# A change to a kernel

A Trainium2 kernel in raw Bass. Each change is traced through the code before it is run; then its result is given, and at the end why.

## The inputs

The reference program's inputs, by name, type and shape:

~~~text
L0_attn_a_x: float32 [2, 1024, 128]
L0_attn_a_Wq: float32 [128, 128]
L0_attn_a_Wk: float32 [128, 128]
L0_attn_a_Wv: float32 [128, 128]
L0_attn_a_Wo: float32 [128, 128]
L0_attn_b_fwd_a_logit: float32 [128]
L0_attn_b_fwd_Wx: float32 [128, 128]
L0_attn_b_fwd_bx: float32 [128]
L0_attn_b_fwd_Wgx: float32 [128, 128]
L0_attn_b_fwd_bgx: float32 [128]
L0_attn_b_fwd_Wga: float32 [128, 128]
L0_attn_b_fwd_bga: float32 [128]
L0_attn_b_fwd_Wo: float32 [128, 128]
L0_attn_b_fwd_bo: float32 [128]
L0_attn_b_bwd_a_logit: float32 [128]
L0_attn_b_bwd_Wx: float32 [128, 128]
L0_attn_b_bwd_bx: float32 [128]
L0_attn_b_bwd_Wgx: float32 [128, 128]
L0_attn_b_bwd_bgx: float32 [128]
L0_attn_b_bwd_Wga: float32 [128, 128]
L0_attn_b_bwd_bga: float32 [128]
L0_attn_b_bwd_Wo: float32 [128, 128]
L0_attn_b_bwd_bo: float32 [128]
L0_attn_b_ld_W: float32 [128, 128]
L0_attn_b_ld_b: float32 [128]
L0_ffn_weight: float32 [128, 128]
L0_ffn_alpha: float32 [1]
L0_ffn_bias: float32 [128]
L1_attn_a_Wq: float32 [128, 128]
L1_attn_a_Wk: float32 [128, 128]
L1_attn_a_Wv: float32 [128, 128]
L1_attn_a_Wo: float32 [128, 128]
L1_attn_a_bo: float32 [128]
L1_attn_b_W_query: float32 [16, 128, 8]
L1_attn_b_W_key: float32 [16, 128, 8]
L1_attn_b_W_val: float32 [16, 128, 8]
L1_attn_b_W_out: float32 [16, 8, 128]
L1_ffn_Wg: float32 [128, 8]
L1_ffn_We: float32 [128, 128]
L1_ffn_be: float32 [128]
~~~

## The kernel

This version passes the check below. Parts that the changes do not touch are left out, as marked.

~~~python
from contextlib import ExitStack
import numpy as np
import concourse.bass as bass
from concourse import mybir
ALU = mybir.AluOpType
ACT = mybir.ActivationFunctionType
AX = mybir.AxisListType
F32 = mybir.dt.float32
BF16 = mybir.dt.bfloat16
F16 = mybir.dt.float16
P = 128
B, S = 2, 1024
N = B * S
NC = N // 512
NT = N // P
H, D = 16, 8
# ... lines 17 to 21 left out
WT = -(-S // QT)
# ... lines 23 to 28 left out
UNITS = B * H
KT = S // P
# ... lines 31 to 45 left out
WG = ((0, 4), (4, 4), (8, 3))
OW = 3 * QT
W_NAMES = ["wq0", "wk0", "wv0", "wo0", "f_x", "f_gx", "f_ga", "f_o", "b_x", "b_gx", "b_ga", "b_o", "ld",
# ... lines 49 to 53 left out
def build(nc, xT, weights, biases, wg, out, stages=8):
    with ExitStack() as ctx:
        def sb(name, shape, dt=F32):
            return ctx.enter_context(nc.sbuf_tensor(name, shape, dt))
        def sem(name):
            return ctx.enter_context(nc.semaphore(name))
        qw_dram = nc.dram_tensor("qw_dram", (4 * D, H, B * QW), BF16).ap()
        kw_dram = nc.dram_tensor("kw_dram", (4 * D, H, B * KW), BF16).ap()
        mw_dram = nc.dram_tensor("mw_dram", (UNITS, 32, P), BF16).ap()
        ow_dram = nc.dram_tensor("ow_dram", (B, H, 32, 4 * OW), F32).ap()
# ... lines 64 to 70 left out
        def bk(i):
            return wide[:, i, :] if i < 6 else bank[i - 6][:, :]
# ... lines 73 to 75 left out
        xp = sb("xp", [P, B, PADW])
        W = sb("W", [P, len(W_NAMES), P])
        bias = sb("bias", [P, len(B_NAMES)])
        wgs = sb("wgs", [P, E])
        ident = sb("ident", [P, P])
        identb = sb("identb", [P, P], BF16)
        ones = sb("ones", [P, P])
# ... lines 83 to 88 stand in the diff
        maskk = sb("maskk", [P, WT, QT], BF16)
        hmask = sb("hmask", [P, H])
        hmaskT = sb("hmaskT", [H, H, D + 1])
        rowsel = sb("rowsel", [P, P])
        mrow = sb("mrow", [P, 512])
        mtmp = sb("mtmp", [P, 512])
# ... lines 95 to 102 left out
        V = sb("V", [P, B * WT, H, D + 1])
        aT = sq
# ... lines 105 to 108 left out
        o = PAIRS * B * KW // 2
# ... lines 110 to 116 left out
        partf = [[blocks(t, 3 * S // 2 * i, S) for i in range(2)] for t in (scr, xcsq)]
# ... lines 118 to 122 left out
        KQs = sb("KQs", [P, PAIRS * B * QW], BF16)
# ... lines 124 to 129 left out
        onesb = sb("onesb", [P // 2, PAIRS * B * KW // 64], BF16)
        sel = sb("sel", [4 * H, 4, P])
        selw = sb("selw", [P, 8, P])
        denw = sb("denw", [P, B, P])
        q0f = sb("q0f", [P, B, 3])
        q0m = sb("q0m", [P, B, 3, H], BF16)
        s0 = [t[0:H, o - KW:o].rearrange("p (t k) -> p t k", t=WT) for t, o in ((scr, 6496), (xcsq, 2 * N))]
        s0s = sb("s0s", [H, B, 4])
        s0t = sb("s0t", [P, B, WT, H])
        o0 = sb("o0", [H, B, H, D + 1])
        o0s = sb("o0s", [H, B, D + 1])
        z0 = sb("z0", [H, B, H, D])
        q0x = sb("q0x", [H, B, 3])
        q0o = sb("q0o", [P, B])
# ... lines 144 to 146 left out
        tall = scr[:, 5 * S:5 * S + 256].rearrange("p (t j) -> p t j", j=32)
        parts = scr[:, 5 * S + 256:5 * S + 384].bitcast(BF16)
        rows = scr[:, 5 * S + 384:5 * S + 512].bitcast(BF16)
        quarter = scr[:, 5 * S + 512:5 * S + 768].bitcast(BF16).rearrange("p (g c) -> p g c", g=4)
        mgb = scr[:, 4 * S:5 * S]
# ... lines 152 to 168 left out
        x_new = sem("x_new")
# ... lines 170 to 184 left out
        ws_ready, ws_exp = sem("ws_ready"), sem("ws_exp")
        wv_done = sem("wv_done")
        w_den, w_in, w_rden = sem("w_den"), sem("w_in"), sem("w_rden")
# ... lines 188 to 196 left out
        pv_done, pv_evac = sem("pv_done"), sem("pv_evac")
# ... lines 198 to 201 left out
        rb_mm = sem("rb_mm")
        g0 = sem("g0")
        g0v = sem("g0v")
        g0a = sem("g0a")
        at_out, o_mm = sem("at_out"), sem("o_mm")
# ... lines 207 to 217 left out
        def w(name):
            return W[:, WI[name], :]
        def bcol(name):
            return bias[:, BI[name]:BI[name] + 1]
        def xch(t, c):
            return t[:, 512 * c:512 * c + 512]
# ... lines 224 to 310 left out
        def _(sp):
            for c in range(NC):
                sp.dma_start(xch(x, c), xT[:, 512 * c:512 * c + 512]).then_inc(x_loaded, 16)
# ... lines 314 to 331 left out
            def windowed_attention():
                def store(b, k):
                    sp.wait_ge(part3, 2 * len(WG) * b + len(WG) * (2 - k))
# ... lines 335 to 353 left out
                def heads_out(u):
                    b, p, r, h = place_w(u)
                    sp.wait_ge(pv_evac, u + 1)
                    sp.dma_start(ow_dram[b, h, :, :].rearrange("r (c q) -> c r q", c=4),
                                 ow[:, u % 4, :]).then_inc(o_out[u % 4], 16)
                def batch_in(b):
                    for j in range(4):
                        sp.wait_ge(o_out[j], 16 * H * (b + 1) // 4)
                    sp.dma_start(denw[:, b, :], ow_dram[b, :, D, 0:S].rearrange("h (g q) -> h g q", g=8)).then_inc(w_den, 16)
                    sp.dma_start(aT[:, S * b:S * b + S], ow_dram[b, :, 0:D, 0:S]).then_inc(w_in, 16)
                for k in (1, 0):
                    store(0, k)
                load_group(0)
                load_group(1)
                sp.wait_ge(win_const, 1)
                for u in range(AHEAD_W - 1):
                    turned(u, mw_dram[u, :, :])
                    if u:
# ... lines 372 to 375 left out
                for u in range(UNITS):
                    if u + AHEAD_W - 1 < UNITS:
                        turned(u + AHEAD_W - 1, mw_dram[u + AHEAD_W - 1, :, :])
                    if u + AHEAD_W - 2 < UNITS:
# ... lines 380 to 388 left out
                heads_out(UNITS - 2)
                heads_out(UNITS - 1)
                batch_in(1)
            def store_full(k, b, j, parts):
                dst = (qf_dram if k else kf_dram)[j * D:j * D + D, :, S * b:S * b + S].rearrange("d h c -> h d c")
                sp.dma_start(dst, parts[k][:, STORED[k][j], :]).then_inc(part_out[k], 16)
            def full_attentions():
                def load_group(g):
                    b, p0 = g // GROUPS, g % GROUPS * 2
                    for odd in range(2):
                        for k, (t, dram) in enumerate(((kop, kf_dram), (qop, qf_dram))):
                            rows_in(t[:, p0:p0 + 2, S * b:S * b + S], 64 * odd, k,
                                    dram[:, 2 * p0 + odd:2 * p0 + 4:2, S * b:S * b + S], op_in[2 * g + odd])
                def shift(i):
                    s, j = UNITS + i, UNITS + i // 2
                    b, y, p, r, h = place(i)
                    sp.wait_ge(nm_out[j % 4], 16 * (j // 4 + 1))
                    at, o = S * b + 512 * y, 8 * (i % 2)
                    sp.dma_start(qop[r + KR:r + KR + 2, p, at:at + 512],
                                 m_dram[i // 2, o:o + 8, :].rearrange("(a c) q -> a (c q)", a=2)).then_inc(nm_in[s % 8], 16)
                def pair(i):
                    turned(UNITS + i // 2, m_dram[i // 2, :, :])
                    shift(i)
                    shift(i + 1)
                def heads_out(i):
                    s = UNITS + i
                    sp.wait_ge(pv_evac, s + 1)
                    sp.dma_start(o_dram[i // H, i % H, :, :, :].rearrange("r c q -> c r q"), of[:, s % 4, :]).then_inc(o_out[s % 4], 16)
                def block_in(blk):
                    for j in range(4):
                        sp.wait_ge(o_out[j], 16 * (UNITS + H * (blk + 1)) // 4)
                    sp.dma_start(denf[:, blk % 4, :], o_dram[blk, :, D, :, :].rearrange("h c q -> c h q")).then_inc(o_den, 16)
                    at = 512 * (blk % 4)
                    sp.dma_start(aT[:, at:at + 512], o_dram[blk, :, 0:D, :, :].rearrange("h r c q -> h r (c q)")).then_inc(o_in[blk % 4], 16)
# ... lines 423 to 425 left out
                def sums_spread(blk):
# ... lines 427 to 430 left out
                    sp.dma_start(xc[:, at:at + 512], d_dram[blk, :, :, :].rearrange("h c q -> h (c q)").unsqueeze(1)
# ... lines 432 to 492 left out
        def _(pool):
# ... lines 494 to 561 left out
            def add_means(t):
                pool.wait_ge(mt_evac, t + 1)
                pool.tensor_tensor(mrow[:, :], mrow[:, :], mtmp[:, :], ALU.add).then_inc(mt_add, 1)
            if nst > 0:
                for u in range(UNITS):
                    pool.wait_ge(wx_read, len(WG) * (u + 1))
                    split_shift(u, nmw[0:QT, u % 4, :], QT, u, 0)
            def recurrent():
                pool.wait_ge(xn_ready, NC * 3)
                for c in range(NC):
                    pool.tensor_tensor(xch(x, c), xch(x, c), xn(c), ALU.add).then_inc(r_sum, 1)
                for n in range(2 * NC):
                    pool.wait_ge(r_decay, n + 1)
                    a = rb[:, 1, 512 * n:512 * n + 512]
                    pool.tensor_tensor(rc[:, 512 * n:512 * n + 512], a, a, ALU.mult).then_inc(r_square, 1)
                for i, (d, c) in enumerate(ORDER):
                    if c >= 2:
# ... lines 579 to 582 left out
                        pool.tensor_tensor(g, g, rc[:, 512 * n:512 * n + 512], ALU.mult).then_inc(r_drive, 1)
            pool.wait_ge(pv_evac, UNITS)
# ... lines 585 to 605 left out
            def chain(r, name):
                if name in ("div0", "div1"):
# ... lines 608 to 610 left out
                    pool.tensor_tensor(xch(aT, c), xch(aT, c), xch(xc, c), ALU.mult).then_inc(c_div, 1)
                if name in ("square1", "square2") and r != LAST:
                    pool.wait_ge(mx_read, m_index[r, "mean" + name[-1]] + 1)
                    for c in RUN_CHUNKS[r]:
                        pool.tensor_tensor(xch(sq, c), xch(xc, c), xch(xc, c), ALU.mult).then_inc(c_square, 1)
# ... lines 616 to 626 left out
                if name == "add" and r != LAST:
                    pool.wait_ge(mx_read, m_index[r, "gate"] + 1)
                    for c in RUN_CHUNKS[r]:
                        pool.tensor_tensor(xch(x, c), xch(x, c), xch(xc, c), ALU.add).then_inc(c_x, 1)
# ... lines 631 to 650 left out
        def _(pe):
            def mm(o, l, r, start=True, stop=True, **kw):
                return nc.tensor.matmul(o, l, r, start=start, stop=stop, **kw)
            def track(c, i, chunk):
                for g in range(4):
                    ins = mm(bk(TRACK)[32 * g:32 * g + 32, P * c:P * c + P], wmean[:, i:i + 1].broadcast_to((P, 32)),
                             chunk[:, P * g:P * g + P])
                if c == NC - 1:
                    ins.then_inc(mt_mm, 1)
            def layernorm(k, tracked, after=None):
                def mean(c):
                    if k == 0:
                        pe.wait_ge(x_loaded, 16 * (c + 1))
                    else:
                        pe.wait_ge(x_new, NC * (k - 1) + c + 1)
# ... lines 666 to 672 left out
                    mm(bk(MEAN[c % 2]), meanw[:, :], xch(x, c)).then_inc(ln_mean, 1)
# ... lines 674 to 707 left out
            def ternary():
                pe.wait_ge(tw, 1)
                pe.wait_ge(pv_evac, 7)
# ... lines 711 to 772 left out
            def zero_values():
                pe.wait_ge(g0v, 4)
# ... lines 775 to 780 left out
            def zero_column():
                pe.wait_ge(g0v, 14)
# ... lines 783 to 786 left out
            def keep_busy(count, o):
                cols = maskk[:, :, :].rearrange("p t k -> p (t k)")[:, 0:512]
                for _ in range(count):
                    mm(o, identb[:, :], cols)
            def windowed_attention():
# ... lines 792 to 812 left out
                def mask_scores(u, g):
# ... lines 814 to 820 left out
                    if n >= 3:
                        pe.wait_ge(ws_exp, n - 2)
                    mm(bk(3 + g)[:, 0:k * QT], identb[:, :], maskk[:, t:t + k, :].rearrange("p t k -> p (t k)"))
                def scores(u, g, y):
# ... lines 825 to 829 left out
                    if y == t + WG[g][1] - 1:
                        ins.then_inc(ws_ready, 1)
                def values(u):
                    b, p, r, h = place_w(u)
                    pe.wait_ge(ws_exp, len(WG) * (u + 1))
                    if u == 0:
                        pe.wait_ge(g0v, 4)
                    if u == 1:
                        pe.wait_ge(g0v, 6)
                    if u == 5:
                        pe.wait_ge(g0v, 15)
# ... lines 841 to 843 left out
                    if u >= 2:
                        pe.wait_ge(pv_evac, u - 1)
# ... lines 846 to 853 left out
                pe.wait_ge(g0v, 1)
                zero_scores(0)
                keep_busy(8, bk(7))
                for u in range(AHEAD_W):
                    for g, (t, k) in enumerate(WG):
# ... lines 859 to 861 left out
                        keep_busy(1, bk(7))
# ... lines 863 to 867 left out
                for u in range(UNITS):
                    ahead = u + AHEAD_W < UNITS
                    if u == 4:
                        zero_column()
                    if u % 6 == 3:
                        pe.wait_ge(pv_evac, u - 1)
                        keep_busy(12, bk(6 + u % 2))
                    for g, (t, k) in enumerate(WG):
# ... lines 876 to 886 left out
                values(UNITS - 1)
            def spread_means():
                pe.wait_ge(xn_ready, NC * 5)
                pe.wait_ge(mt_add, 4)
                for c in range(NC):
                    for g in range(4):
                        ins = mm(bk(g)[:, P * c:P * c + P], rowsel[32 * g:32 * g + 32, :],
                                 mrow[32 * g:32 * g + 32, P * c:P * c + P])
# ... lines 895 to 901 stand in the diff
                    return 2 * (n % 2)
                def score_entry(n):
                    if n >= 3:
                        pe.wait_ge(sc_exp, n - 2)
                    return bk(4 + n % 3)
                def maximum(i, c, half):
# ... lines 908 to 914 left out
                    q0 = S * b + 512 * y + P * c
                    k0 = S * b + 512 * half
# ... lines 917 to 919 left out
                def scores(i, t):
                    b, y, p, r, h = place(i)
                    if t == 0:
                        pe.wait_ge(nm_in[(UNITS + i) % 8], 16 * ((UNITS + i) // 8 + 1))
                    q0, k0 = S * b + 512 * y, S * b + P * t
                    mm(score_entry(s_index[i, t]), kop[r:r + KR + 2, p, k0:k0 + P],
                       qop[r:r + KR + 2, p, q0:q0 + 512]).then_inc(sc_ready, 1)
                def values(i, t):
# ... lines 928 to 930 left out
                    if t == 0:
                        pe.wait_ge(pv_evac, UNITS + i)
# ... lines 933 to 945 left out
                def fill(r, count):
                    if r == LAST:
                        keep_busy(count, bk(7))
                def chain(r, name):
# ... lines 950 to 960 left out
                    if name == "wo":
# ... lines 962 to 964 left out
                        for j, c in enumerate(chunks):
                            if r != LAST:
                                pe.wait_ge(c_div, 4 * (layer - 1) + c + 1)
                            ins = mm(wide[:, k + j, :], w("wo%d" % layer), xch(aT, c))
                    if name in ("mean1", "mean2"):
# ... lines 970 to 972 left out
                        for j, c in enumerate(chunks):
                            if name == "mean2":
                                pe.wait_ge(c_x, summed(r) + j + 1)
                            ins = mm(wide[:, k + j, :], meanw[:, :], xch(x, c))
# ... lines 977 to 984 left out
                    if name == "logits":
                        fill(r, FILL["logits"])
                        pe.wait_ge(mx_read, m_index[r, "norm1"] + 1)
                        for g in range(4):
                            ins = mm(wide[32 * g:32 * g + E, k, 0:32 * tiles], wgs[:, :],
                                     columns(xp[:, b, HALF:HALF + S], t0 % KT, tiles, g))
# ... lines 991 to 1012 left out
                for i in range(AHEAD):
                    for c in range(4):
                        for half in range(2):
                            maximum(i, c, half)
                        keep_busy(2, bk(7))
# ... lines 1018 to 1020 left out
                for tick in range(END):
# ... lines 1022 to 1027 left out
                    if tick == 4 * ALL_SLOTS:
                        for t in range(KT - LAG, KT):
                            values(ALL_SLOTS - 1, t)
                        pe.wait_ge(pv_evac, UNITS + ALL_SLOTS)
                    for r, name in steps_at(tick):
                        chain(r, name)
                    if LAG <= 2 * tick < KT * ALL_SLOTS:
                        for k in (2 * tick - LAG, 2 * tick + 1 - LAG):
                            values(k // KT, k % KT)
# ... lines 1037 to 1056 stand in the diff
                pe.wait_ge(xn_ready, NC * (1 + 2 * k) + c + 1)
                mm(bk(4 + c), tern[:, :], xn(c)).then_inc(f_mm, 1)
                if c == NC - 1:
                    for j in range(NC):
                        track(j, 2, xn(j))
            def recurrent_in(d, c):
# ... lines 1063 to 1067 left out
            def recurrent():
# ... lines 1069 to 1091 left out
                keep_busy(24, bk(7))
                outs(0, 0)
                keep_busy(5, bk(7))
                outs(1, 0)
                keep_busy(4, bk(7))
# ... lines 1097 to 1101 left out
                for c in range(NC):
                    track(c, 1, rb[:, 0, 512 * c:512 * c + 512])
# ... lines 1104 to 1116 left out
                if stage == 4:
                    layernorm(stage, stage)
                    spread_means()
                    project_full(1)
                    full_attentions()
        @block.scalar
# ... lines 1123 to 1128 stand in the diff
                        act.wait_ge(ln_cent, NC * MEANS[k] + c + 1)
                    else:
                        act.wait_ge(x_new, NC * (k - 1) + c + 1)
                    fn(xch(sq, c), xch(x, c), ACT.Square).then_inc(ln_sq, 1)
                def root(c):
                    act.wait_ge(ln_var, NC * k + c + 1)
                    fn(ln_std_s[:, P * c:P * c + P], bk(4 + c % 2)[:, 0:P], ACT.Sqrt, bias=epsc[:, 0:1]).then_inc(ln_std, 1)
                def keep_means():
                    act.wait_ge(mt_mm, tracked + 1)
# ... lines 1138 to 1145 stand in the diff
                    root(1)
                    square(3)
                    keep_means()
                else:
                    keep_means()
                    root(0)
# ... lines 1152 to 1156 left out
            def project_window():
                act.wait_ge(xn_ready, NC)
                for b in range(B):
                    act.copy(xwin[b][:, :, P - 1:P],
                             xp[:, b, HALF:HALF + 1].unsqueeze(1).broadcast_to((P, WT, 1))).then_inc(win_first, 1)
                def second(m, r, o):
                    act.wait_ge(residue, m + 1)
                    fn(o, r, ACT.Copy).then_inc(part2, 1)
                before = None
                m = 0
                for n, (kind, b, _, cols, at) in enumerate(chunks()):
                    src = bk(n % CBUF)[:, 0:cols]
                    act.wait_ge(proj_mm, n + 1)
                    if kind == "v":
                        fn(V[:, at:at + cols // P, :, 0:D], src.rearrange("p (t h d) -> p t h d", h=H, d=D),
                           ACT.Copy).then_inc(part_v, 1)
                    else:
                        k = int(kind == "q")
                        o = (partk, partq)[k][b][:, :, at:at + cols]
                        fn(o[:, 0, :], src, ACT.Copy).then_inc(part1, 1)
# ... lines 1177 to 1182 left out
            def project_full(layer):
                def second(k, c, m):
                    act.wait_ge(fp_res, m + 1)
                    fn(partf[c // 2][k][:, 1, 512 * (c % 2):512 * (c % 2) + 512], res[:, m % 3, :],
                       ACT.Copy).then_inc(fp_second, 1)
                before = None
                for n, (kind, c, m) in enumerate(halves(layer), 3 * NC * (layer - 1)):
                    act.wait_ge(fp_mm, n + 1)
                    src = bk(4 + n % CBUF)
                    if kind == "v":
                        fn(V[:, 4 * c:4 * c + 4, :, 0:D], src.rearrange("p (t h d) -> p t h d", h=H, d=D),
                           ACT.Copy).then_inc(fp_v, 1)
                    else:
                        k = int(kind == "q")
                        fn(partf[c // 2][k][:, 0, 512 * (c % 2):512 * (c % 2) + 512], src,
                           ACT.Copy).then_inc(fp_first, 1)
                    if before:
# ... lines 1200 to 1205 stand in the diff
                    for t in range(0, WT, 5):
                        k = min(5, WT - t)
                        n = min(k * QT, S - t * QT)
                        src = bk(3 + t // 5)[0:H, 0:n]
                        dst = s0[b][:, t:t + k, HALF:HALF + QT] if n == k * QT else s0[b][:, t, HALF:HALF + n]
                        if n == k * QT:
                            src = src.rearrange("p (t k) -> p t k", k=QT)
                        ins = fn(dst, src, ACT.Exp, bias=s0s[:, b, 1:2], scale=SCALE)
                    ins.then_inc(g0a, 1)
            def windowed_attention():
                for k in range(2):
                    act.wait_ge(partw_out[k], 64)
                def weights(u, g):
                    n = len(WG) * u + g
                    t, k = WG[g]
# ... lines 1221 to 1223 left out
                    fn(ptw[:, u % 4, QT * t:QT * (t + k)], bk(3 + g)[:, 0:k * QT], ACT.Exp,
                       scale=SCALE).then_inc(ws_exp, 1)
                def values_out(u):
# ... lines 1227 to 1229 left out
                    fn(ow[:, u % 4, :], bk(6 + u % 2)[:, 0:OW], ACT.Copy).then_inc(pv_evac, 1)
                for u in range(UNITS):
                    for g in range(len(WG)):
# ... lines 1233 to 1235 left out
                values_out(UNITS - 1)
            def full_attentions():
                def weights(i, t):
# ... lines 1239 to 1243 left out
                    fn(ptf[:, n % PTS, :], bk(4 + e % 3), ACT.Exp, scale=SCALE).then_inc(sc_exp, 1)
                def values_out(i):
                    s = UNITS + i
                    act.wait_ge(pv_done, KT * (i + 1))
                    act.wait_ge(o_out[s % 4], 16 * (s // 4))
                    fn(of[:, s % 4, :], bk(7)[:, 0:P], ACT.Copy).then_inc(pv_evac, 1)
                def chain(r, name):
                    chunks = RUN_CHUNKS[r]
                    ts = slice(4 * chunks[0], 4 * chunks[-1] + 4)
                    if name == "square1" and r == LAST:
                        act.wait_ge(mx_read, m_index[r, "mean1"] + 1)
                        for c in chunks:
                            fn(xch(sq, c), xch(xc, c), ACT.Square).then_inc(c_square, 1)
                    if name == "exp":
                        act.wait_ge(mx_read, m_index[r, "logits"] + 1)
                        v = me[:, ts, :]
                        fn(v, v, ACT.Exp).then_inc(c_exp, 1)
                    if name in ("we0", "we1"):
# ... lines 1262 to 1265 left out
                        fn(mgb[:, 512 * j:512 * j + 512], bk(4 + e % 3), ACT.Identity, bias=bcol("be")).then_inc(sc_exp, 1)
                    if name in ("k0", "k1", "q0", "q1"):
# ... lines 1268 to 1271 left out
                        fn(partf[0][k][:, 0, 512 * j:512 * j + 512], wide[:, 2 * (n % 2), :],
# ... lines 1273 to 1289 left out
            def recurrent():
                def states(d, c):
                    act.wait_ge(r_u_mm, NC * d + c + 1)
                    fn(rg[:, 1 + d, 512 * c:512 * c + 512], bk(4 + c), ACT.Identity, bias=bcol("fb"[d] + "_bx")).then_inc(r_u, 1)
# ... lines 1294 to 1299 left out
                for c in range(NC):
                    act.wait_ge(xn_ready, NC * 2 + c + 1)
                    fn(rg[:, 0, 512 * c:512 * c + 512], xn(c), ACT.Gelu_apprx_tanh).then_inc(r_gelu, 1)
                fn(eas[:, 0:1], bcol("f_a"), ACT.Sigmoid).then_inc(ea_ready, 1)
                fn(eas[:, 1:2], bcol("b_a"), ACT.Sigmoid).then_inc(ea_ready, 1)
# ... lines 1305 to 1311 left out
                for d, c in ORDER:
# ... lines 1313 to 1315 left out
                    fn(v, v, ACT.Sqrt, scale=-1.0, bias=ones[:, 0:1]).then_inc(r_root, 1)
# ... lines 1317 to 1334 left out
        def _(dve):
            def tt(o, a, b, op):
                return nc.vector.tensor_tensor(o, a, b, op)
            def layernorm(k):
                def centre(c):
                    dve.wait_ge(ln_mean, NC * MEANS[k] + c + 1)
                    tt(xch(x, c), xch(x, c), bk(MEAN[c % 2]), ALU.subtract).then_inc(ln_cent, 1)
                def rstd(c):
                    dve.wait_ge(ln_std, NC * k + c + 1)
                    nc.vector.reciprocal(ln_rstd_s[:, P * c:P * c + P], ln_std_s[:, P * c:P * c + P]).then_inc(ln_rstd, 1)
                def normalise(c):
                    dve.wait_ge(ln_b, NC * k + c + 1)
                    tt(quarters(xn(c)), quarters(xch(x, c)), wide[:, 0:4, P * c:P * c + P], ALU.mult).then_inc(xn_ready, 1)
# ... lines 1348 to 1353 left out
            def centre_weights():
                for i, name in enumerate(CENTRED + ("tern",)):
# ... lines 1356 to 1358 left out
                    nc.vector.tensor_reduce(wsum[:, i:i + 1], v, AX.X, ALU.add).then_inc(w_sum, 1)
                dve.wait_ge(w_sum, 3)
                nc.vector.tensor_scalar(wmean[:, :], wsum[:, :], 1.0 / P, None, ALU.mult).then_inc(w_scaled, 1)
# ... lines 1362 to 1365 left out
            def centre_biases():
# ... lines 1367 to 1371 left out
                tt(b, b, m, ALU.subtract).then_inc(b_centred, 1)
                dve.wait_ge(b_centred, 1)
                tt(bmean[:, :], bmean[:, :], bk(6)[:, 409:410], ALU.add).then_inc(b_sum, 1)
# ... lines 1375 to 1377 left out
            def ternary():
                dve.wait_ge(tw_sum, 1)
                nc.vector.tensor_scalar(ts_[:, 1:2], bk(6)[:, 400:401], 1.0 / (P * P), 0.7,
                                        ALU.mult, ALU.mult).then_inc(tw, 1)
                dve.wait_ge(tw, 2)
                nc.vector.tensor_scalar(ts_[:, 2:3], ts_[:, 1:2], -1.0, None, ALU.mult).then_inc(tw, 1)
                dve.wait_ge(tw, 3)
                nc.vector.tensor_scalar(tg[:, 0, :], w("tern"), ts_[:, 1:2], bcol("alpha"), ALU.is_gt, ALU.mult)
                nc.vector.tensor_scalar(tg[:, 1, :], w("tern"), ts_[:, 2:3], bcol("alpha"), ALU.is_lt,
                                        ALU.mult).then_inc(tw, 1)
                dve.wait_ge(tw, 4)
                tt(tern[:, :], tg[:, 0, :], tg[:, 1, :], ALU.subtract).then_inc(tw, 1)
            def project_window():
# ... lines 1391 to 1398 left out
                def third(m, r, o, k):
                    dve.wait_ge(part2, m + 1)
                    tt(o[:, 2, :], r, o[:, 1, :], ALU.subtract).then_inc(part3, 1)
                before = None
                m = 0
                for n, (kind, b, _, cols, at) in enumerate(chunks()):
                    if kind == "v" and b == 0 and at == 0:
                        windows(1)
                    if kind != "v":
# ... lines 1408 to 1412 left out
                        tt(r, bk(n % CBUF)[:, 0:cols], o[:, 0, :], ALU.subtract).then_inc(residue, 1)
# ... lines 1414 to 1419 left out
            def project_full(layer):
                def third(k, c, m):
                    dve.wait_ge(fp_second, m + 1)
                    o = partf[c // 2][k][:, :, 512 * (c % 2):512 * (c % 2) + 512]
                    tt(o[:, 2, :], res[:, m % 3, :], o[:, 1, :], ALU.subtract).then_inc(fp_third, 1)
# ... lines 1425 to 1437 left out
            def zero_heads():
# ... lines 1439 to 1447 left out
                ins.then_inc(g0v, 1)
            def zero_maximum(b):
# ... lines 1450 to 1458 left out
                nc.vector.tensor_scalar(s0s[:, b, 1:2], s0s[:, b, 0:1], -SCALE, None, ALU.mult).then_inc(g0v, 1)
            def zero_turned():
                dve.wait_ge(g0, 3)
                nc.vector.tensor_copy(s0t[:, :, :, :].rearrange("p b t h -> p (b t h)"),
                                      bk(6)[:, 0:B * WT * H]).then_inc(g0v, 1)
            def zero_divide():
                dve.wait_ge(g0, 4)
                k = 6
                for b in range(B):
                    tt(o0[:, b, :, :], bk(7)[0:H, 160 * b:160 * b + H * (D + 1)].rearrange("p (h d) -> p h d", h=H),
                       hmaskT[:, :, :], ALU.mult).then_inc(g0v, 1)
                dve.wait_ge(g0v, 6)
                for b in range(B):
                    nc.vector.tensor_reduce(o0s[:, b, :], o0[:, b, :, :].rearrange("p h d -> p d h"), AX.X,
                                            ALU.add).then_inc(g0v, 1)
                    dve.wait_ge(g0v, k + 1)
                    nc.vector.reciprocal(s0s[:, b, 2:3], o0s[:, b, D:D + 1]).then_inc(g0v, 1)
                    dve.wait_ge(g0v, k + 2)
                    nc.vector.tensor_scalar(o0s[:, b, 0:D], o0s[:, b, 0:D], s0s[:, b, 2:3], None,
                                            ALU.mult).then_inc(g0v, 1)
                    dve.wait_ge(g0v, k + 3)
                    tt(z0[:, b, :, :], hmaskT[:, :, 0:D], o0s[:, b, 0:D].unsqueeze(1).broadcast_to((H, H, D)),
                       ALU.mult).then_inc(g0v, 1)
                    k += 4
            def zero_out():
                dve.wait_ge(g0, 5)
                dve.wait_ge(pv_evac, 4)
                nc.vector.tensor_copy(q0o[:, :], bk(7)[:, 400:400 + B]).then_inc(g0v, 1)
# ... lines 1487 to 1491 left out
            def windowed_attention():
                def maximum(u, g):
                    t, k = WG[g]
                    dve.wait_ge(wx_ready, len(WG) * u + g + 1)
# ... lines 1496 to 1498 left out
                def reciprocal(b):
                    dve.wait_ge(w_den, 16 * (b + 1))
                    nc.vector.reciprocal(denw[:, b, :], denw[:, b, :]).then_inc(w_rden, 1)
                zero_maximum(0)
                for u in range(UNITS):
                    for g in range(len(WG)):
# ... lines 1505 to 1517 left out
                        zero_maximum(1)
                    if u == 3:
                        zero_turned()
                    if u == AHEAD_W:
                        zero_divide()
# ... lines 1523 to 1529 stand in the diff
                for c in range(NC):
                    v = quarters(xch(x, c))
                    nc.vector.scalar_tensor_tensor(v, wide[:, 0:4, P * c:P * c + P], bmean[:, 0:1], v, ALU.add,
                                                   ALU.add).then_inc(x_out, 1)
            def full_attentions():
# ... lines 1535 to 1546 left out
                def reciprocal(blk):
                    dve.wait_ge(o_den, 16 * (blk + 1))
                    v = denf[:, blk % 4, :]
                    if blk < 4:
                        d(nc.vector.tensor_scalar(v, v, DEN_EPS, None, ALU.add))
                    nc.vector.reciprocal(rdenf[:, blk % 4, :], v).then_inc(o_rden, 1)
                def chain(r, name):
# ... lines 1554 to 1573 left out
                    def wide8(t):
                        return t.unsqueeze(2).broadcast_to((P, tiles, E))
                    shifted, hot = me[:, ts, :], mw[:, ts, :]
                    onehot = moh[:, E * t0:E * (t0 + tiles)].rearrange("p (t e) -> p t e", e=E)
                    if name == "sel":
                        for c in chunks:
                            dve.wait_ge(o_in[c], 16 * layer)
                        tt(aT[:, span], aT[:, span], both, ALU.mult).then_inc(mx_read, 1)
                    if name == "wo":
                        if layer == 1:
                            nc.vector.scalar_tensor_tensor(x[:, span], both, bcol("bo"), x[:, span], ALU.add,
                                                           ALU.add).then_inc(mx_read, 1)
                        else:
                            tt(x[:, span], both, x[:, span], ALU.add).then_inc(mx_read, 1)
                    if name in ("mean1", "mean2"):
                        tt(xc[:, span], x[:, span], both, ALU.subtract).then_inc(mx_read, 1)
                    if name in ("var1", "var2"):
                        d(nc.vector.transpose(turned(tiles), wide[:, k, 0:32 * tiles]))
                        nc.vector.tensor_scalar(lns[:, 0, ts], tall[:, 0:tiles, 0], LN_EPS, None, ALU.add).then_inc(mx_read, 1)
                    if name in ("norm1", "norm2"):
                        at = HALF + P * (t0 % KT)
                        tt(by_group(xp[:, b, at:at + P * tiles]), by_group(xc[:, span]), grouped(both),
                           ALU.mult).then_inc(mx_read, 1)
                    if name == "logits":
# ... lines 1598 to 1600 left out
                        tt(shifted, logits, wide8(small(0)), ALU.subtract)
                        tt(hot, logits, wide8(small(0)), ALU.is_equal).then_inc(mx_read, 1)
                    if name == "onehot":
                        dve.wait_ge(mx_read, m_index[r, "logits"] + 1)
                        d(tt(hot, hot, rank[:, ts, :], ALU.mult))
                        d(nc.vector.tensor_reduce(small(4), hot, AX.X, ALU.max))
                        tt(onehot, hot, wide8(small(4)), ALU.is_equal).then_inc(c_onehot, 1)
                    if name == "total":
                        dve.wait_ge(c_exp, r + 1)
                        d(nc.vector.tensor_reduce(small(1), shifted, AX.X, ALU.add))
                        d(nc.vector.reciprocal(small(3), small(1)))
                    if name == "count":
# ... lines 1613 to 1615 left out
                        d(nc.vector.tensor_tensor_scan(mt2[:, :, :].rearrange("p e t -> p (e t)"),
                                                       keep[:, :, :].rearrange("p e t -> p (e t)"),
                                                       mt1[:, :, :].rearrange("p e t -> p (e t)"), 0.0, ALU.mult, ALU.add))
                        d(tt(mt2[:, :, ts], mt2[:, :, ts], mt1[:, :, ts], ALU.subtract))
                        tt(mloc[:, ts, :], before, mt2[:, :, ts].rearrange("p e t -> p t e"), ALU.add).then_inc(mx_read, 1)
                        dve.wait_ge(mx_read, n + 1)
                        d(nc.vector.scalar_tensor_tensor(mloc[:, ts, :], mloc[:, ts, :], float(CAP), onehot, ALU.is_le,
                                                         ALU.mult))
                        d(nc.vector.tensor_reduce(small(5), mloc[:, ts, :], AX.X, ALU.add))
                        tt(mgate[:, ts], small(5), small(3), ALU.mult).then_inc(c_gate, 1)
                    if name == "gate":
                        dve.wait_ge(sc_exp, s_index[r, "we%d" % (len(chunks) - 1)] + 1)
                        v = mgb[:, 0:P * tiles]
                        tt(by_group(xc[:, span]), grouped(both), by_group(v), ALU.mult).then_inc(mx_read, 1)
                    if name == "add" and r == LAST:
                        dve.wait_ge(mx_read, m_index[r, "gate"] + 1)
                        tt(x[:, span], x[:, span], xc[:, span], ALU.add).then_inc(c_x, 1)
                    if name in ("k0", "k1", "q0", "q1"):
# ... lines 1634 to 1638 left out
                        tt(res[:, m % 3, :], wide[:, k, :], partf[0][q][:, 0, 512 * j:512 * j + 512],
                           ALU.subtract).then_inc(mx_read, 1)
                for i in range(AHEAD):
                    for c in range(4):
                        maximum(i, c)
                        if c == 0 and i and i % 2 == 0:
                            turn(UNITS + i // 2 - 1, UNITS + i - 1)
                for tick in range(END):
                    i, c = tick // 4 + AHEAD, tick % 4
                    if i < ALL_SLOTS:
                        maximum(i, c)
                        if c == 0 and i % 2 == 0:
                            turn(UNITS + i // 2 - 1, UNITS + i - 1)
                    if i == ALL_SLOTS and c == 0:
                        turn(UNITS + i // 2 - 1, UNITS + i - 1)
                    if c == 3 and tick // 4 % H == 2 and H < tick // 4 < ALL_SLOTS:
                        reciprocal(tick // 4 // H - 1)
                    if tick == 4 * ALL_SLOTS:
                        reciprocal(7)
# ... lines 1658 to 1674 stand in the diff
                    nc.vector.scalar_tensor_tensor(xch(x, c), bk(4 + c), bcol("ffn_b"), xch(x, c), ALU.add,
                                                   ALU.add).then_inc(x_new, 1)
            def recurrent():
                tt(eas[:, 2:3], bcol("f_bo"), bcol("b_bo"), ALU.add).then_inc(r_bias, 1)
                dve.wait_ge(r_bias, 1)
                nc.vector.tensor_scalar(eas[:, 3:4], eas[:, 2:3], 0.5, None, ALU.mult).then_inc(r_bias, 1)
                dve.wait_ge(ea_ready, 2)
                for d in range(2):
                    for c in range(NC):
# ... lines 1684 to 1687 left out
                        nc.vector.tensor_scalar(a, a, eas[:, d:d + 1], None, ALU.mult).then_inc(r_decay, 1)
                        g = rb[:, 0, at:at + 512]
                        tt(g, g, rg[:, 1 + d, 512 * c:512 * c + 512], ALU.mult).then_inc(r_in, 1)
                def scan(d, b):
                    at = N * d + S * b
                    a, g, h = rb[:, 1, at:at + S], rb[:, 0, at:at + S], rg[:, 1 + d, S * b:S * b + S]
                    if d:
                        a, g, h = a[:, ::-1], g[:, ::-1], h[:, ::-1]
                    nc.vector.tensor_tensor_scan(h, a, g, 0.0, ALU.mult, ALU.add).then_inc(r_scan, 1)
                dve.wait_ge(r_decay, 2 * NC)
                dve.wait_ge(r_in, 2 * NC)
                for i, (d, c) in enumerate(ORDER[0:NC]):
# ... lines 1700 to 1702 left out
                    tt(g, g, rc[:, at:at + 512], ALU.mult).then_inc(r_in, 1)
# ... lines 1704 to 1709 left out
                for c in range(NC):
                    dve.wait_ge(r_out_mm, c + 1)
                    nc.vector.scalar_tensor_tensor(rg[:, 0, 512 * c:512 * c + 512], bk(c), 0.5, xn(c), ALU.mult,
                                                   ALU.add).then_inc(r_y, 1)
                for c in range(NC):
                    dve.wait_ge(r_ld_mm, c + 1)
                    dve.wait_ge(r_sum, c + 1)
                    nc.vector.scalar_tensor_tensor(xch(x, c), bk(4 + c), bcol("ld_b"), xch(x, c), ALU.add,
                                                   ALU.add).then_inc(x_new, 1)
# ... lines 1719 to 1750 left out
    bs.update(ld_b=a["L0_attn_b_ld_b"], ffn_b=a["L0_ffn_bias"], bo=a["L1_attn_a_bo"], be=a["L1_ffn_be"],
              alpha=np.repeat(a["L0_ffn_alpha"], P))
# ... lines 1753 to 1764 left out
~~~

## The check

Each version is built for the chip and then run in the instruction-level simulator with its race detector on. The run must end, and the outputs must be finite and agree with the reference within bounds. A version can fail by a data race, a semaphore race, a deadlock, NaN or inf, wrong values, a read of memory that it has not written, or a refusal by the build. The simulator fills memory that was never written with NaN and refuses most reads of bytes that still belong to an earlier tile.

## Change 1, to the kernel above

~~~diff
--- before.py
+++ after.py
@@ -83,6 +83,7 @@
         meanw = sb("meanw", [P, P])
         tri = sb("tri", [P, P])
         epsc = sb("epsc", [P, 1])
+        tabled = sb("tabled", [P, 1])
         keep = sb("keep", [P, E, NT])
         rank = sb("rank", [P, NT, E])
         maskq = sb("maskq", [P, WT, P], BF16)
@@ -895,7 +896,7 @@
                 ins.then_inc(mt_spread, 1)
             def full_attentions():
                 pe.wait_ge(x_out, NC)
-                keep_busy(40, bk(7))
+                keep_busy(48, bk(7))
                 def entry(n):
                     if n >= 2:
                         pe.wait_ge(mx_read, n - 1)
@@ -1037,20 +1038,23 @@
             def project_out_window():
                 pe.wait_ge(wx_read, len(WG) * UNITS)
                 pe.wait_ge(moe_const, 1)
-                for c in range(NC):
-                    pe.wait_ge(w_rden, c // 2 + 1)
-                    if c == 3:
-                        pe.wait_ge(ws_exp, len(WG) * UNITS)
-                    for j in range(4):
-                        ins = mm(bk(c)[:, j * P:j * P + P], selw[:, 4 * (c % 2) + j, :], denw[:, c // 2, :])
-                    ins.then_inc(rb_mm, 1)
-                pe.wait_ge(pv_evac, UNITS)
-                pe.wait_ge(g0v, 16)
+                pe.wait_ge(ws_exp, len(WG) * UNITS)
                 pe.wait_ge(w_centred, 3)
-                for c in range(NC):
-                    pe.wait_ge(at_out, c + 1)
-                    track(c, 0, xch(aT, c))
-                    mm(bk(4 + c), w("wo0"), xch(aT, c)).then_inc(o_mm, 1)
+                for b in range(B):
+                    pe.wait_ge(w_rden, b + 1)
+                    for c in (2 * b, 2 * b + 1):
+                        for j in range(4):
+                            ins = mm(bk(c)[:, j * P:j * P + P], selw[:, 4 * (c % 2) + j, :], denw[:, c // 2, :])
+                        ins.then_inc(rb_mm, 1)
+                    pe.wait_ge(g0v, 16 + b)
+                    if b:
+                        pe.wait_ge(pv_evac, UNITS)
+                    for c in (2 * b, 2 * b + 1):
+                        pe.wait_ge(at_out, c + 1)
+                        track(c, 0, xch(aT, c))
+                        mm(bk(4 + c), w("wo0"), xch(aT, c)).then_inc(o_mm, 1)
+                    if b == 0:
+                        keep_busy(6, bk(3))
             def ffn(k, c):
                 if c == 0:
                     pe.wait_ge(tw, 5)
@@ -1123,6 +1127,8 @@
         def _(act):
             def fn(o, i, f, **kw):
                 return nc.scalar.activation(o, i, f, **kw)
+            def table(f):
+                fn(tabled[:, 0:1], epsc[:, 0:1], f)
             def layernorm(k, tracked):
                 def square(c):
                     if k in MEANS:
@@ -1138,8 +1144,12 @@
                     if tracked >= 2:
                         act.wait_ge(mt_add, tracked - 1)
                     fn(mtmp[:, :] if tracked else mrow[:, :], bk(TRACK), ACT.Copy).then_inc(mt_evac, 1)
+                if k < 3:
+                    table(ACT.Sqrt)
                 square(0)
                 square(1)
+                if k == 3:
+                    table(ACT.Sqrt)
                 if k in MEANS:
                     root(0)
                     square(2)
@@ -1200,6 +1210,7 @@
                         second(*before)
                     before = (k, c, m) if kind != "v" else None
             def query_zero():
+                table(ACT.Exp)
                 act.wait_ge(q0_const, 2)
                 for b in range(B):
                     act.wait_ge(g0v, 2 + b)
@@ -1523,7 +1534,6 @@
                     if u == H + 10:
                         reciprocal(0)
                 turn(UNITS - 1, UNITS - 1)
-                reciprocal(1)
             def true_x():
                 dve.wait_ge(mt_spread, 1)
                 dve.wait_ge(b_sum, 1)
@@ -1658,17 +1668,20 @@
                     for r, name in steps_at(tick):
                         chain(r, name)
             def add_projection():
-                for c in range(NC):
-                    dve.wait_ge(w_in, 16 * (c // 2 + 1))
-                    dve.wait_ge(rb_mm, c + 1)
-                    tt(xch(aT, c), xch(aT, c), bk(c), ALU.mult).then_inc(at_out, 1)
-                    if c == 2:
-                        dve.wait_ge(at_out, 3)
-                        nc.vector.tensor_copy(aT.rearrange("p (b s) -> p b s", b=B)[:, :, 0:1],
-                                              q0o[:, :].unsqueeze(2)).then_inc(g0v, 1)
-                for c in range(NC):
-                    dve.wait_ge(o_mm, c + 1)
-                    tt(xch(x, c), bk(4 + c), xch(x, c), ALU.add).then_inc(x_new, 1)
+                for b in range(B):
+                    if b:
+                        dve.wait_ge(w_den, 16 * (b + 1))
+                        nc.vector.reciprocal(denw[:, b, :], denw[:, b, :]).then_inc(w_rden, 1)
+                    for c in (2 * b, 2 * b + 1):
+                        dve.wait_ge(w_in, 16 * (b + 1))
+                        dve.wait_ge(rb_mm, c + 1)
+                        tt(xch(aT, c), xch(aT, c), bk(c), ALU.mult).then_inc(at_out, 1)
+                        if c == 2 * b:
+                            dve.wait_ge(at_out, c + 1)
+                            nc.vector.tensor_copy(aT[:, S * b:S * b + 1], q0o[:, b:b + 1]).then_inc(g0v, 1)
+                    for c in (2 * b, 2 * b + 1):
+                        dve.wait_ge(o_mm, c + 1)
+                        tt(xch(x, c), bk(4 + c), xch(x, c), ALU.add).then_inc(x_new, 1)
             def ffn(k):
                 for c in range(NC):
                     dve.wait_ge(f_mm, NC * k + c + 1)
~~~

### Trace

1. The hunks in order.
- `tabled` [P, 1] fp32 is added, 4 bytes per partition.
- The full attention start runs `keep_busy(48, bk(7))` instead of 40.
- `project_out_window` now works per batch b: banks 0 to 3 for `rb_mm`, bank TRACK for `track`, banks 4 to 7 for `o_mm`, and a filler on bank 3. Its waits on `ws_exp` and `w_centred` move first, `g0v` becomes 16 + b, and `pv_evac` is taken only for b = 1.
- ACT gains `table(f)`, called in `layernorm` and `query_zero`.
- `reciprocal(1)` leaves the DVE windowed attention.
- `add_projection` works per batch, with that reciprocal at the start of b = 1 and two one-column copies from `q0o`.

2. Could the new order of waits deadlock? PE, b = 0: `w_rden` >= 1 comes from `reciprocal(0)` at u == H + 10, then `rb_mm` reaches 2. DVE, b = 0: `w_in` 16, `rb_mm` 1, `at_out` 1, wait `at_out` 1, copy, then `rb_mm` 2, `at_out` 2, then wait `o_mm` 1. PE meanwhile needs `g0v` 16, then `at_out` 1 and 2, and gives `o_mm` 1 and 2. DVE gives `x_new` 1 and 2, waits `w_den` 32, and makes `w_rden` 2. PE passes, and `rb_mm` reaches 4. DVE gives `at_out` 3, the second copy, `at_out` 4. PE passes `g0v` 17 and gives `o_mm` 3 and 4. The last trip ends with no cycle.

3. Are 16 and 17 the right `g0v` values? `zero_heads` gives 1, and `query_zero` waits `2 + b`, so the maxima give 2 and 3. `zero_turned` gives 4, matching `pe.wait_ge(g0v, 4)`. `zero_divide` gives 5 and 6, then four per batch up to 14. `zero_out` gives 15. The copies give 16 and 17.

4. Can the early waits on `w_centred` 3 and `ws_exp` block PE before `rb_mm`? ACT needs nothing from `project_out_window` for `ws_exp`. The old PE waited `w_centred` before any `o_mm`, while the old DVE needed `rb_mm` in `add_projection`. If DVE made `w_centred` after `add_projection`, the old code would hang on `o_mm`; it could not be made inside that function either. So it is made before it.

5. Does b = 0 touch a bank that ACT still reads, now that the `pv_evac` wait is gone from it? `values_out(30)` reads bank 6 and `values_out(31)` bank 7. For c = 0, 1 `o_mm` writes banks 4 and 5, and the filler writes bank 3. Those are the banks `bk(3 + g)` that the window exponentials read, and `ws_exp` >= 96 closes all 32 units. Banks 6 and 7 are written for c = 2, 3 after `pv_evac` 32.

6. Which bank is TRACK? Its constant is left out. The passing code constrains it. `track(c)` alternates with full-bank `mm(bk(4 + c), ...)`, so a TRACK in 4 to 7 would be overwritten or lie in a bank DVE reads. Bank 3 would be written while DVE's `at_out` 4 still reads it. That leaves 0, 1 or 2. With bank 0, `track(0)` follows `at_out` 1, which ended DVE's read of bank 0, and the b = 1 spreads go to banks 2 and 3, so the columns survive. With bank 1, `track(0)` could meet the read of bank 1 for c = 1; with bank 2 the b = 1 spread would erase the means. The old `g0v` 16 followed `at_out` 3 and covered those; the new one follows `at_out` 1. The printed lines do not settle the constant, so this stays open.

7. Filler on bank 3: during it DVE reads banks 4 and 5. The c = 3 spread overwrites bank 3 on the same PE queue; the Trainium skill's tensor engine page states that matmuls start and complete in program order. DVE reads it after `rb_mm` 4. `maskk` and `identb` are already used by earlier fillers.

8. Does the split copy read finished `q0o`, and land in the right columns? PE waited `g0v` 15 in `values(5)`, long before `rb_mm` 1, and DVE waits on `rb_mm` 1. The columns are 0 and 1024, each the first of its batch. Each copy follows the product over the same bytes through `at_out` c + 1, and PE reads after 16 or 17.

9. `aT = sq`, and `x_new` 1 now arrives before batch 1 is finished. ACT's `square(0)` of layer norm 1 writes chunk 0 after `x_new` 1, which follows `o_mm` 1, the last PE reader of that chunk. Chunk 1 is alike with 2. Batch 1's DMA writes columns 1024 up, and `square(2)` waits for `x_new` 3. The bytes do not meet.

10. `denw`: the reciprocal for b = 1 writes `denw[:, 1, :]` while PE may read only `denw[:, 0, :]`. It waits `w_den` 32, the full total, and PE reads it after `w_rden` 2. The `w_in` 16 wait stands with the same two DMA increments as earlier.

11. `table` runs `fn(tabled[:, 0:1], epsc[:, 0:1], f)`. Both operands are SBUF, fp32, one element, legal for ACT. `tabled` is written before any read and nobody reads it. Who writes `epsc` before the first call? Formerly its first ACT read was in `root(0)`, behind `ln_var`. Now `table(ACT.Sqrt)` in layer norm 0 precedes the `ln_cent` wait in `square(0)`. The write of `epsc` and the start of ACT's program are left out. If nothing earlier orders them, this is a data race or an unwritten read; the printed lines do not decide it. Later calls follow `root` reads that were already ordered.

12. `keep_busy(48, bk(7))` adds eight writes to a bank that forty already wrote behind the same `x_out` wait, before any `values` there, so it brings no new neighbour.

13. Weighing: counts, waits, bank uses and column overlays close. The riskiest new access is ACT's first read of `epsc`, followed by `track` in TRACK with only `at_out` 1 passed. Both rest on omitted lines; for the latter, bank 0 is closed by `pe.wait_ge(at_out, c + 1)`. No certain fault follows from the printed code, so a pass is expected, with a data race over `epsc` as the main alternative.

Verdict before the run: it passes the check (chance of passing: 64 in 100).

### Result

The version failed with a semaphore race.

~~~text
SemaphoreRace: SP (I-360) increments semaphore 163:w_in from 16 to 32 and is not ordered after DVE (I-18801)'s wait for it >= 16, which can be met by SP (I-292) (incremented it to 16) and also by this update: on hardware the wait may pass after either.
~~~

## Trying a fix

The message says that SP's increment of `w_in` from 16 to 32 is ordered after neither DVE's wait for 16 nor the increment that met it. Both increments come from the aT loads in `batch_in(0)` and `batch_in(1)`. The second load is issued after waits on `o_out`, and none of these covers the first load's completion. The change removes `reciprocal(1)`, with its wait for `w_den` 32, from before `add_projection`, and DVE reaches `dve.wait_ge(w_in, 16 * (b + 1))` for b = 0 while the second load can still be outstanding. A repair must order increment two after increment one. A wait in `batch_in(1)` does so, keeps the early batch 0 and needs no new semaphore. The `w_den` wait in `reciprocal(0)` likely precedes its second increment through the later units' maxima.

~~~diff
--- before.py
+++ after.py
@@ -362,4 +362,6 @@
                         sp.wait_ge(o_out[j], 16 * H * (b + 1) // 4)
                     sp.dma_start(denw[:, b, :], ow_dram[b, :, D, 0:S].rearrange("h (g q) -> h g q", g=8)).then_inc(w_den, 16)
+                    if b:
+                        sp.wait_ge(w_in, 16 * b)
                     sp.dma_start(aT[:, S * b:S * b + S], ow_dram[b, :, 0:D, 0:S]).then_inc(w_in, 16)
                 for k in (1, 0):
~~~

With SP holding 16 before it issues the second load, that load's increment follows the one that DVE's wait counted, which makes it safe. The first load depends on nothing later, so the new wait adds no cycle and leaves every total unchanged. The remaining risk is a fault hidden behind this one: `track` for batch 0 may meet a DVE read or be overwritten if TRACK is not bank 0, or a later `table` call may fail. The other counts closed in the trace. Chance of passing: 82 in 100.

The patched version passed the check.

The pass confirms that the added wait cures this race; the patched version was not run on a chip. "A repair must order increment two after increment one" is too narrow: ordering it after DVE's wait would also do. The patch gives up any overlap of the two `aT` loads, and SP's later work waits with the second. The remark on `w_den` rests partly on left-out lines, and the check reported nothing there.

## Why change 1 failed

For a wait for at least a count, an uncounted increment is safe when ordered after the wait or after the increments that it counted; this is the race detector's rule. In the kernel above, DVE's wait for `w_den` 32, on a load that SP issued after the first `aT` load, stood before the same wait. On a chip the failing version could multiply stale `aT` bytes if the first copy were still landing, though the long gap makes it improbable.

The trace in hindsight. Step 10 went wrong. It says "The `w_in` 16 wait stands with the same two DMA increments as earlier" and stops there. It never asks whether the increment to 32 is ordered after the wait for 16 or after the first increment. The body of `batch_in` shows no such wait before its copies. The call `batch_in(0)` and some SP lines after it are left out, but the printed ones suffice to raise the suspicion.

Step 2 is true, but it asked only whether each wait can be met, which finds deadlocks and not a wait that two increments can meet. Step 13's statement that counts and waits close is therefore false.

The suspicion over `epsc` in step 11 and the doubt about TRACK in step 6 concern code that the patched version keeps. It passed the check with them, so the simulator reports neither.

To carry over. When a change moves a consumer's intermediate wait earlier, and a later DMA raises the same semaphore, look for a wait that holds that DMA's issue until the consumer has passed or until the earlier DMA's increment has arrived.
